# Token gather for the expert blocks of the mixture-of-experts phase issued one block earlier on the GpSimd queue, with the slot tables widened to match

A Trainium2 kernel in raw Bass, reviewed for correctness before it was run.

## The reference

~~~python
import numpy as np
import jax
import jax.numpy as jnp
def _softmax(x, axis=-1):
    return jax.nn.softmax(x, axis=axis)
def _gelu(x):
    return jax.nn.gelu(x, approximate=True)
def _silu(x):
    return jax.nn.silu(x)
def _sigmoid(x):
    return jax.nn.sigmoid(x)
def _layernorm(x, axis=-1, eps=1e-05):
    m = jnp.mean(x, axis=axis, keepdims=True)
    v = jnp.var(x, axis=axis, keepdims=True)
    return (x - m) / jnp.sqrt(v + eps)
def _scatter_add(tgt, idx, src, axis=0):
    return tgt.at[idx].add(src)
def _segment_sum(src, seg, n):
    return jax.ops.segment_sum(src, seg, n)
kernel_name = 'mk_gps_d1_gnn_r8_dbdb60'
def setup_inputs(seed: int=0):
    np.random.seed(seed)
    _w = jnp.asarray
    def _rec_inputs():
        import jax
        import jax.numpy as jnp
        _gk = jax.random.key(seed)
        x = -6.415e-05 + 1 * jax.random.normal(jax.random.fold_in(_gk, 1), (1250, 1024), jnp.float32)
        src = jax.random.randint(jax.random.fold_in(_gk, 2), (20000,), 0, 1250, jnp.int32)
        dst = jnp.minimum((1250 * jax.random.uniform(jax.random.fold_in(_gk, 3), (20000,)) ** 2.0).astype(jnp.int32), 9999)
        _o = jnp.argsort(dst, stable=True)
        src = src[_o]
        dst = dst[_o]
        return (x, src, dst)
    x, src, dst = _rec_inputs()
    def _L0_gnn_setup():
        import jax, jax.numpy as jnp
        import numpy as np
        NEG_SLOPE = 0.1
        EPS = 1e-05
        key = jax.random.key(seed)
        k1, k2, k3, k4, k5 = jax.random.split(key, 5)
        N, E, DIN, DOUT = (1250, 20000, 1024, 1024)
        x = jax.random.normal(k1, (N, DIN), dtype=jnp.float32)
        W = jax.random.normal(k2, (DIN, DOUT), dtype=jnp.float32) * 0.02
        a = jax.random.normal(k3, (1, 2 * DOUT), dtype=jnp.float32) * 0.02
        src = jax.random.randint(k4, (E,), 0, N, dtype=jnp.int64)
        dst = jax.random.randint(k5, (E,), 0, N, dtype=jnp.int64)
        return {'x': x, 'W': W, 'a': a, 'src': src, 'dst': dst}
    _L0_gnn_all = _L0_gnn_setup()
    _L0_gnn_in = {k: v for k, v in _L0_gnn_all.items() if k in ('W', 'a')}
    del _L0_gnn_all
    def _L0_mix_setup():
        import jax, jax.numpy as jnp
        import numpy as np
        B, N, D = (4, 512, 1024)
        key = jax.random.key(seed)
        kx, kql, kqr, kk, kv = jax.random.split(key, 5)
        std = 1.0 / D
        return {'x': jax.random.normal(kx, (B, N, D), dtype=jnp.float32), 'w_query_left': jax.random.normal(kql, (D, D), dtype=jnp.float32) * std, 'w_query_right': jax.random.normal(kqr, (D, D), dtype=jnp.float32) * std, 'w_key': jax.random.normal(kk, (D, D), dtype=jnp.float32) * std, 'w_value': jax.random.normal(kv, (D, D), dtype=jnp.float32) * std}
    _L0_mix_all = _L0_mix_setup()
    _L0_mix_in = {k: v for k, v in _L0_mix_all.items() if k in ('w_query_left', 'w_query_right', 'w_key', 'w_value')}
    del _L0_mix_all
    def _L0_ffn_setup():
        import jax, jax.numpy as jnp
        import numpy as np
        B, S, D, E, K = (4, 256, 1024, 8, 2)
        EPS, W_THRES, TEMP = (0.0001, 0.1, 1.0)
        key = jax.random.key(seed)
        k1, k2, k3, k4, k5 = jax.random.split(key, 5)
        x = jax.random.normal(k1, (B, S, D), dtype=jnp.float32)
        gate_W = jax.random.normal(k2, (D, E), dtype=jnp.float32) * 0.02
        gate_b = jnp.zeros((E,), dtype=jnp.float32)
        expert_W = jax.random.normal(k3, (E, D, D), dtype=jnp.float32) * 0.02
        expert_b = jnp.zeros((E, D), dtype=jnp.float32)
        return {'x': x, 'gate_W': gate_W, 'gate_b': gate_b, 'expert_W': expert_W, 'expert_b': expert_b}
    _L0_ffn_all = _L0_ffn_setup()
    _L0_ffn_in = {k: v for k, v in _L0_ffn_all.items() if k in ('gate_W', 'gate_b', 'expert_W', 'expert_b')}
    del _L0_ffn_all
    return {'x': x, 'src': src, 'dst': dst, 'L0_gnn_W': _L0_gnn_in['W'], 'L0_gnn_a': _L0_gnn_in['a'], 'L0_mix_w_query_left': _L0_mix_in['w_query_left'], 'L0_mix_w_query_right': _L0_mix_in['w_query_right'], 'L0_mix_w_key': _L0_mix_in['w_key'], 'L0_mix_w_value': _L0_mix_in['w_value'], 'L0_ffn_gate_W': _L0_ffn_in['gate_W'], 'L0_ffn_gate_b': _L0_ffn_in['gate_b'], 'L0_ffn_expert_W': _L0_ffn_in['expert_W'], 'L0_ffn_expert_b': _L0_ffn_in['expert_b']}
def reference(x, src, dst, L0_gnn_W, L0_gnn_a, L0_mix_w_query_left, L0_mix_w_query_right, L0_mix_w_key, L0_mix_w_value, L0_ffn_gate_W, L0_ffn_gate_b, L0_ffn_expert_W, L0_ffn_expert_b):
    import jax
    import jax.numpy as jnp
    def _L0_gnn_ref(x, W, a, src, dst):
        import jax, jax.numpy as jnp
        import numpy as np
        NEG_SLOPE = 0.1
        EPS = 1e-05
        N = x.shape[0]
        d = W.shape[1]
        h = x @ W
        a_l, a_r = (a[0, :d], a[0, d:])
        al = h @ a_l
        ar = h @ a_r
        e = jnp.exp(-jax.nn.leaky_relu(al[src] + ar[dst], negative_slope=NEG_SLOPE))
        rowsum = jax.ops.segment_sum(e, src, num_segments=N)
        h_prime = jax.ops.segment_sum(e[:, None] * h[dst], src, num_segments=N)
        h_prime = h_prime / (rowsum[:, None] + EPS)
        return jax.nn.elu(h_prime)
    def _L0_mix_ref(x, w_query_left, w_query_right, w_key, w_value):
        import jax, jax.numpy as jnp
        import numpy as np
        B, N, D = (4, 512, 1024)
        query_left = jnp.einsum('bnd,de->bne', x, w_query_left)
        query_right = jnp.einsum('bnd,de->bne', x, w_query_right)
        key = jnp.einsum('bnd,de->bne', x, w_key)
        value = jnp.einsum('bnd,de->bne', x, w_value)
        query = query_left * query_right
        kv_attn = jnp.einsum('bnd,bne->bde', key, value)
        linear_attn = jnp.einsum('bnd,bde->bne', query, kv_attn)
        return linear_attn
    def _L0_ffn_ref(x, gate_W, gate_b, expert_W, expert_b):
        import jax, jax.numpy as jnp
        import numpy as np
        B, S, D, E, K = (4, 256, 1024, 8, 2)
        EPS, W_THRES, TEMP = (0.0001, 0.1, 1.0)
        scores = jnp.maximum((x @ gate_W + gate_b) / TEMP, EPS)
        p = jax.nn.softmax(scores, axis=-1)
        _, topk_idx = jax.lax.top_k(p, K)
        topk_mask = jax.nn.one_hot(topk_idx, E, dtype=p.dtype).sum(-2) > 0
        w = jnp.maximum(p, W_THRES)
        w_gather = jnp.take_along_axis(w, topk_idx, axis=-1)
        total = jax.lax.stop_gradient(w_gather.sum(-1, keepdims=True))
        w = w / total
        comb = jnp.where(topk_mask, w, jnp.zeros_like(w))
        y = jnp.einsum('bsd,edf->bsef', x, expert_W) + expert_b
        out = jnp.einsum('bsef,bse->bsf', y, comb) / K
        return out
    xn = _layernorm(x, axis=-1)
    x = x + _L0_gnn_ref(xn, L0_gnn_W, L0_gnn_a, src, dst) + _L0_mix_ref(xn[None], L0_mix_w_query_left, L0_mix_w_query_right, L0_mix_w_key, L0_mix_w_value)[0]
    x = x + _L0_ffn_ref(_layernorm(x, axis=-1)[None], L0_ffn_gate_W, L0_ffn_gate_b, L0_ffn_expert_W, L0_ffn_expert_b)[0]
    return x
_drawn_inputs = setup_inputs
def setup_inputs(seed=0):
    import zlib
    import numpy as np
    out = dict(_drawn_inputs(seed))
    spreads = {'L0_ffn_gate_b': (0.0, 0.592), 'L0_ffn_expert_b': (0.0, 0.8)}
    factors = {'L0_mix_w_query_left': 8.0,
     'L0_mix_w_query_right': 8.0,
     'L0_mix_w_key': 8.0,
     'L0_mix_w_value': 8.0,
     'L0_gnn_a': 8.0}
    for name, (base, spread) in spreads.items():
        noise = np.random.default_rng([zlib.crc32(name.encode()), seed]).standard_normal(out[name].shape)
        drawn = base * np.exp(spread * noise) if base else spread * noise
        out[name] = jnp.asarray(drawn.astype(out[name].dtype))
    for name, factor in factors.items():
        out[name] = (out[name] * factor).astype(out[name].dtype)
    return out
~~~

## The kernel before

This version passed the check below.

Parts that the change does not touch are left out, as marked.

~~~python
from contextlib import ExitStack
import concourse.bass as bass
from concourse import mybir
def gps_layer(nc, x, src, dst, gnn_W, gnn_a, w_ql, w_qr, w_key, w_value, gate_W, gate_b, expert_W, expert_b, out):
    f32, f32r = mybir.dt.float32, mybir.dt.float32r
    f16, bf16, i32, i16 = mybir.dt.float16, mybir.dt.bfloat16, mybir.dt.int32, mybir.dt.int16
    ALU, ACT, AX = mybir.AluOpType, mybir.ActivationFunctionType, mybir.AxisListType
    P = 128
    N, D = x.shape
    E = src.shape[0]
    NE = expert_b.shape[0]
    NT = (N + P - 1) // P
    KB = D // P
    HALF = 512
    NH = D // HALF
    MB = HALF // P
    ROWS = [min(P, N - t * P) for t in range(NT)]
    EP = 125
    EC = E // EP
    assert EP * EC == E
    NB = 7
    CK = 4
    GE = CK * P
    NG = (E + NT * GE) // GE
    NG += NG % 2
    NC = NG * CK
    NW = (N + 3) // 4 * 4
    NEG_SLOPE, GNN_EPS, LN_EPS, GATE_EPS, W_THRES, TOPK = 0.1, 1e-5, 1e-5, 1e-4, 0.1, 2
    NBLK = (TOPK * N + NE * P) // P
    NSLOT = NBLK + 1
    AT_ONCE = 3
    F32_MAX = 3.4028234e38
    SCOLS = [(c, min(HALF, NW - c)) for c in range(0, NW, HALF)]
    base = (nc.sbuf_base + 31) // 32 * 32
    RING, BIG, ACC, RAW, QT, SMALL = 0, 16384, 36864, 47104, 49152, 52224
    ctx = ExitStack()
    with ctx:
        def at(name, word, shape, dt=f32):
            return nc.alloc_sbuf_tensor_at(name, shape, dt, offset=base + 4 * word)
        small_at = [SMALL]
        def small(name, shape, dt=f32):
            words = 1
            for s in shape[1:]:
                words *= s
            if dt == f16:
                words = (words + 1) // 2
            t = at(name, small_at[0], shape, dt)
            small_at[0] += (words + 7) // 8 * 8
            assert base + 4 * small_at[0] <= nc.sbuf_usable_end
            return t
        def sem(name):
            return ctx.enter_context(nc.semaphore(name))
        w_hi = [at(f"w_hi{s}", RING + 8192 * s, [P, KB, HALF], f32r) for s in range(2)]
        w_lo = [at(f"w_lo{s}", RING + 8192 * s + 4096, [P, KB, HALF], f32r) for s in range(2)]
        w_raw = at("w_raw", RAW, [P, 2, 2, HALF])
        acc = at("acc", ACC, [P, NT, D])
        xn_hi = at("xn_hi", BIG, [P, NT, D], f32r)
        xn_lo = at("xn_lo", BIG + 10240, [P, NT, D], f32r)
        UPPER = [sum(KB - i for i in range(m)) * P for m in range(KB)]
        NUP = UPPER[-1] + P
        LOWER = {}
        for m in range(KB):
            for n in range(m + 1, KB):
                LOWER[(n, m)] = len(LOWER) * P
        NLOW = len(LOWER) * P
        gu_hi = at("gu_hi", ACC, [P, NUP], f32r)
        gu_lo = at("gu_lo", ACC + NUP, [P, NUP], f32r)
        gl_hi = at("gl_hi", BIG, [P, NLOW], f32r)
        gl_lo = at("gl_lo", BIG + NLOW, [P, NLOW], f32r)
        T0 = BIG + 2 * NLOW
        t_hi = at("t_hi", T0, [P, KB, HALF], f32r)
        t_lo = at("t_lo", T0 + 4096, [P, KB, HALF], f32r)
        kv_out = at("kv_out", T0 + 8192, [P, 4, HALF])
        xt_hi = at("xt_hi", BIG, [P, KB, N], f32r)
        xt_lo = at("xt_lo", BIG + KB * N, [P, KB, N], f32r)
        qt_hi = at("qt_hi", QT, [P, 3, MB, P], f32r)
        qt_lo = at("qt_lo", QT + 1536, [P, 3, MB, P], f32r)
        a_bc = at("a_bc", QT, [P, 2 * D])
        a_junk = at("a_junk", QT + 2 * D, [P, D])
        h_hi = at("h_hi", BIG, [P, NT, D], f32r)
        h_lo = at("h_lo", BIG + 10240, [P, NT, D], f32r)
        cnt = at("cnt", RING, [P, NT, NW], i16)
        al_bc = at("al_bc", RING + 6400, [P, NT * P])
        hot_s = at("hot_s", QT, [P, CK, NW], f16)
        hot_d = at("hot_d", QT + 2560, [P, CK, P], f16)
        iota128 = at("iota128", QT + 2816, [P, P], f16)
        nodes16 = at("nodes16", RAW, [P, NT * P], f16)
        zeros16 = at("zeros16", QT + 2880, [P, P], f16)
        diag = at("diag", RAW + 640, [P, NT, P])
        R1 = RING + 8192
        src_i = at("src_i", R1, [P, EC], i32)
        dst_i = at("dst_i", R1 + 160, [P, EC], i32)
        tile_i = at("tile_i", R1 + 320, [P, EC], i32)
        pos_i = at("pos_i", R1 + 480, [P, EC], i32)
        tile_f = at("tile_f", R1 + 640, [P, EC])
        pos_f = at("pos_f", R1 + 800, [P, EC])
        in_tile = at("in_tile", R1 + 960, [P, NT, EC], f16)
        run = at("run", R1 + 1760, [P, NT, EC], f16)
        place = at("place", R1 + 2560, [P, NT, EC])
        tri = at("tri", R1 + 4160, [P, P])
        tiles10 = at("tiles10", R1 + 4288, [P, NT])
        ends = at("ends", R1 + 4368, [P, NT + 1])
        tot = at("tot", R1 + 4384, [P, NT])
        gb_i = at("gb_i", R1 + 4400, [P, NT], i32)
        gb_f = at("gb_f", R1 + 4416, [P, NT])
        gb_cum = at("gb_cum", R1 + 4432, [P, NT])
        place0 = at("place0", R1 + 4448, [P, NT])
        HS = 8
        hot_r = at("hot_r", QT, [P, HS, P], f16)
        hot_c = at("hot_c", QT + 512, [P, HS, 2, NC], f16)
        QE = QT + 512 + HS * NC
        pos_lo = at("pos_lo", QE, [P, EC])
        pos_hi = at("pos_hi", QE + 160, [P, EC])
        src1 = at("src1", QE + 320, [P, EC])
        dlo = at("dlo", QE + 480, [P, EC])
        iota16 = at("iota16", QE + 640, [P, NC], f16)
        assert QE + 640 + NC // 2 <= SMALL and NC >= P
        att = at("att", ACC, [P, 2, NT, P])
        att_hi = at("att_hi", ACC + 2560, [P, 2, NT, P], f32r)
        att_lo = at("att_lo", ACC + 5120, [P, 2, NT, P], f32r)
        hp = at("hp", ACC + 7680, [P, 2, D])
        mix_in = at("mix_in", RAW, [P, 2, D])
        x_in = at("x_in", QT, [P, 2, D])
        hneg = at("hneg", QT + 2 * D, [P, D])
        xn2 = at("xn2", RING + 7680, [P, 2, D])
        xg = at("xg", RING + 9728, [P, 2, KB, P])
        gw = at("gw", RING + 11776, [P, KB, NE])
        att_sum = at("att_sum", RING + 12000, [P, 2, P])
        att_part = at("att_part", RING + 12256, [P, NT // 2, P])
        assert NT == 10
        e_hi = [at("e_hi0", RING, [P, KB, D], f32r), at("e_hi1", BIG, [P, KB, D], f32r)]
        e_lo = [at("e_lo0", RING + KB * D, [P, KB, D], f32r), at("e_lo1", BIG + KB * D, [P, KB, D], f32r)]
        e_raw = [at(f"e_raw{k}", BIG + 2 * KB * D + k * D, [P, D]) for k in range(KB)]
        EX = BIG + 3 * KB * D
        gx = at("gx", EX, [P, D])
        lt_hi = at("lt_hi", EX + D, [P, KB, P], f32r)
        lt_lo = at("lt_lo", EX + 2 * D, [P, KB, P], f32r)
        y = at("y", EX + 3 * D, [P, D])
        bias = at("bias", EX + 4 * D, [P, 2, D])
        assert EX + 6 * D <= RAW
        res = at("res", SMALL - D, [P, D])
        G = RAW
        def gate(name, shape, dt=f32):
            nonlocal G
            words = 1
            for d in shape[1:]:
                words *= d
            if dt in (f16, bf16):
                words = (words + 1) // 2
            t = at(name, G, shape, dt)
            G += (words + 7) // 8 * 8
            assert G <= SMALL - D
            return t
        g_p = gate("g_p", [P, NT, NE])
        g_key = gate("g_key", [P, NT, NE])
        g_s2 = gate("g_s2", [P, NT, NE])
        g_one = gate("g_one", [P, NT, NE])
        g_two = gate("g_two", [P, NT, NE])
        g_mask = gate("g_mask", [P, NT, NE])
        g_in = gate("g_in", [P, NE, NT])
# ... lines 161 to 180 left out
        tok_r = gate("tok_r", [P, 2 * NT, P], f16)
        tok_c = gate("tok_c", [P, 2 * NT, NSLOT], f16)
        tok_s = gate("tok_s", [P, 2 * NT, NSLOT], bf16)
        tok_w = gate("tok_w", [P, 2 * NT, 3, NSLOT], bf16)
        w_part = gate("w_part", [P, 3, 2 * NT], bf16)
        w_rest = gate("w_rest", [P, 2 * NT])
        slot_f = gate("slot_f", [P, NSLOT])
        slot_e = gate("slot_e", [P, NSLOT])
        ident = small("ident", [P, P])
        ones = small("ones", [P, P])
# ... lines 191 to 207 left out
        bounds = small("bounds", [P, NE + 1], i32)
        tok_of = small("tok_of", [P, NSLOT], i32)
        row_of = small("row_of", [P, NSLOT], i32)
        w_slot = small("w_slot", [P, NSLOT])
        tok_now = small("tok_now", [P, 1], i32)
        row_now = small("row_now", [P, 1], i32)
# ... lines 214 to 216 left out
        ps = ctx.enter_context(nc.psum_tensor("ps", [P, 8, HALF], f32))
        kv_d = nc.dram_tensor("kv_d", (D, D), f32).ap()
        mix_d = nc.dram_tensor("mix_d", (N, D), f32).ap()
        xn2_d = nc.dram_tensor("xn2_d", (N, D), f32).ap()
        def half(w, h):
            return w.rearrange("(k p) n -> p k n", p=P)[:, :, h * HALF:(h + 1) * HALF]
        CH = [half(w_value, 0), half(w_key, 0), half(w_key, 1), half(w_value, 1), half(w_key, 0), half(w_key, 1),
              half(w_ql, 0), half(w_qr, 0), half(w_ql, 1), half(w_qr, 1), half(kv_d, 0), half(kv_d, 1),
              half(gnn_W, 0), half(gnn_W, 1)]
        C_KV, C_W, C_EXP = 10, 12, 14
        UNITS = 4
# ... lines 228 to 231 left out
        G_PIECES = []
# ... lines 233 to 239 left out
        LOW_KEYS = list(LOWER)
        LOW_BANKS = [LOW_KEYS[i:i + 4] for i in range(0, len(LOW_KEYS), 4)]
# ... lines 242 to 297 left out
        s_ehi, s_elo = sem("s_ehi"), sem("s_elo")
        s_gx, s_tok, s_tr, s_lhi, s_llo, s_mm, s_ye = (sem(n) for n in (
            "s_gx", "s_tok", "s_tr", "s_lhi", "s_llo", "s_mm", "s_ye"))
        s_passed = sem("s_passed")
        s_row, s_put, s_res, s_sum2, s_sc = sem("s_row"), sem("s_put"), sem("s_res"), sem("s_sum2"), sem("s_sc")
        s_chain = sem("s_chain")
# ... lines 304 to 311 left out
        GNN_END = gnn_job[NT - 1] + 3
# ... lines 313 to 318 left out
        def _(sp):
# ... lines 320 to 355 left out
                sp.dma_start(mix_d[t * P:t * P + ROWS[t], :], acc[0:ROWS[t], t, :]).then_inc(s_mixs, 16)
            sp.wait_ge(s_full, first["H0"])
            sp.wait_ge(s_tab_done, 1)
            sp.dma_start(a_bc[:, :], gnn_a.partition_broadcast(P)).then_inc(s_a, 16)
            while u < UNITS * C_EXP:
                load_unit(u)
                u += 1
            sp.wait_ge(s_mixs, 16 * NT)
            sp.wait_ge(s_cnt, NT)
            for t in range(NT + 1):
                if t < NT:
                    if t >= 2:
                        sp.wait_ge(s_x2s[t % 2], 16 * (t // 2))
                    sp.dma_start(mix_in[0:ROWS[t], t % 2, :], mix_d[t * P:t * P + ROWS[t], :]).then_inc(s_mx[t % 2], 16)
                    sp.dma_start(x_in[0:ROWS[t], t % 2, :], x[t * P:t * P + ROWS[t], :]).then_inc(s_mx[t % 2], 16)
                if t == 0:
                    sp.wait_ge(s_full, first["H1"] + NT)
                    sp.dma_start(gw[:, :, :], gate_W.rearrange("(k p) e -> p k e", p=P)).then_inc(s_gw, 16)
                    sp.dma_start(gb[:, :], gate_b.rearrange("(o e) -> o e", o=1).partition_broadcast(P)).then_inc(s_gw, 16)
                if t >= 1:
                    i = t - 1
                    sp.wait_ge(s_xn2, NT + i + 1)
                    sp.dma_start(xn2_d[i * P:i * P + ROWS[i], :], xn2[0:ROWS[i], i % 2, :]).then_inc(s_xn2d[i % 2], 16)
                    sp.dma_start(out[i * P:i * P + ROWS[i], :], x_in[0:ROWS[i], i % 2, :]).then_inc(s_x2s[i % 2], 16)
            def load_expert(e, running=None):
                for k in range(KB):
                    if running is not None and k == AT_ONCE:
                        sp.wait_ge(s_gx, first_block[running] * 16 + 32)
                    if e >= 1:
                        sp.wait_ge(s_elo, KB * (e - 1) + k + 1)
                    sp.dma_start(e_raw[k][:, :], expert_W[e, k * P:(k + 1) * P, :]).then_inc(s_er[k], 16)
            def load_bias(e):
                sp.dma_start(bias[:, e % 2, :], expert_b[e:e + 1, :].partition_broadcast(P)).then_inc(s_bias[e % 2], 16)
            sp.wait_ge(s_x2, NT)
            sp.wait_ge(s_full, GNN_END)
            load_expert(0)
            load_bias(0)
            load_bias(1)
            load_expert(1)
            sp.wait_ge(s_route, 1)
            first_block = [sp.value_load(bounds[0:1, e:e + 1], min_val=0, max_val=NBLK) for e in range(NE + 1)]
            for e in range(NE - 1):
                if e + 2 < NE:
                    load_expert(e + 2, running=e)
                if e >= 1:
                    sp.wait_ge(s_ye, first_block[e] * 2 + 2)
                    load_bias(e + 1)
            sp.wait_ge(s_sc, first_block[NE] * 16 + 16)
            sp.sem_inc(s_passed, 1)
            for i in range(2):
                sp.wait_ge(s_x2s[i], 16 * (NT // 2))
        @block.gpsimd
        def _(pool):
            nc.gpsimd.memset(ident[:, :], 0.0).then_inc(s_pool, 1)
            nc.gpsimd.memset(ones[:, :], 1.0).then_inc(s_const, 1)
            pool.wait_ge(s_pool, 1)
            nc.gpsimd.affine_select(out=ident[:, :], in_=ident[:, :], compare_op=ALU.not_equal, fill=1.0,
                                    base=0, pattern=[[-1, P]], channel_multiplier=1).then_inc(s_const, 1)
            nc.gpsimd.iota(rank[:, :], [[-1, NE]], base=NE, channel_multiplier=0,
                           allow_small_or_imprecise_dtypes=True).then_inc(s_const, 1)
            nc.gpsimd.memset(tri[:, :], 0.0).then_inc(s_pool, 1)
            pool.wait_ge(s_pool, 2)
            nc.gpsimd.affine_select(out=tri[:, :], in_=tri[:, :], compare_op=ALU.is_ge, fill=1.0,
                                    base=0, pattern=[[-1, P]], channel_multiplier=1).then_inc(s_tri, 1)
            nc.gpsimd.iota(tiles10[:, :], [[1, NT]], base=0, channel_multiplier=0,
                           allow_small_or_imprecise_dtypes=True).then_inc(s_tri, 1)
            nc.gpsimd.iota(iota16[:, :], [[1, NC]], base=0, channel_multiplier=0,
                           allow_small_or_imprecise_dtypes=True).then_inc(s_tri, 1)
            pool.wait_ge(s_wlo, UNITS * C_EXP)
            nc.gpsimd.iota(nodes16[:, :], [[1, NT * P]], base=1, channel_multiplier=0,
                           allow_small_or_imprecise_dtypes=True)
            pool.wait_ge(s_diag, NT)
            nc.gpsimd.memset(zeros16[:, :], 0.0)
            nc.gpsimd.iota(iota128[:, :], [[1, P]], base=0, channel_multiplier=0,
                           allow_small_or_imprecise_dtypes=True).then_inc(s_nodes, 1)
            nc.gpsimd.memset(hexp[:, :], -0.5).then_inc(s_pool, 1)
            pool.wait_ge(s_pool, 3)
            def sum_tiles(t):
                pool.wait_ge(s_att, t + 1)
                if t >= 2:
                    pool.wait_ge(s_full, gnn_job[t - 2] + 1)
                if t >= 1:
                    pool.wait_ge(s_sum, t)
                z, o, half_t = att[:, t % 2], att_sum[:, t % 2, :], NT // 2
                nc.gpsimd.tensor_tensor(att_part[:, :, :], z[:, 0:half_t, :], z[:, half_t:NT, :], ALU.add).then_inc(s_part, 1)
                pool.wait_ge(s_part, 3 * t + 1)
                nc.gpsimd.tensor_tensor(att_part[:, 0:2, :], att_part[:, 0:2, :], att_part[:, 2:4, :], ALU.add).then_inc(s_part, 1)
                pool.wait_ge(s_part, 3 * t + 2)
                nc.gpsimd.tensor_tensor(att_part[:, 0, :], att_part[:, 0, :], att_part[:, 1, :], ALU.add).then_inc(s_part, 1)
                pool.wait_ge(s_part, 3 * t + 3)
                nc.gpsimd.tensor_tensor(o, att_part[:, 0, :], att_part[:, 4, :], ALU.add).then_inc(s_sum, 1)
            sum_tiles(0)
            for t in range(NT + 2):
                if t >= 2:
                    pool.wait_ge(s_var, NT + t - 1)
                    nc.gpsimd.tensor_tensor(nt2[:, :], mv[:, 1:2], hexp[:, :], ALU.pow).then_inc(s_sd, 1)
                if t + 1 < NT:
                    sum_tiles(t + 1)
                if 1 <= t <= NT:
                    i = t - 1
                    pool.wait_ge(s_mx[i % 2], 32 * (i // 2 + 1))
                    v = x_in[0:ROWS[i], i % 2, :]
                    nc.gpsimd.tensor_tensor(v, v, mix_in[0:ROWS[i], i % 2, :], ALU.add).then_inc(s_xm, 1)
            pool.wait_ge(s_x2, NT)
            for i in range(2):
                pool.wait_ge(s_x2s[i], 16 * (NT // 2))
            nc.gpsimd.memset(tri2[:, :], 0.0).then_inc(s_pool, 1)
            pool.wait_ge(s_pool, 4)
            nc.gpsimd.affine_select(out=tri2[:, :], in_=tri2[:, :], compare_op=ALU.is_ge, fill=1.0,
                                    base=0, pattern=[[-1, P]], channel_multiplier=1).then_inc(s_tri2, 1)
            nc.gpsimd.iota(tok[:, :], [[P, NT]], base=0, channel_multiplier=1,
                           allow_small_or_imprecise_dtypes=True).then_inc(s_tri2, 1)
            nc.gpsimd.iota(io16[:, :], [[1, P]], base=0, channel_multiplier=0,
                           allow_small_or_imprecise_dtypes=True).then_inc(s_tri2, 1)
            pool.wait_ge(s_gate_used, NT)
            for k in range(KB):
                pool.wait_ge(s_ehi, k + 1)
                nc.gpsimd.tensor_tensor(e_lo[0][:, k, :], e_raw[k][:, :], e_hi[0][:, k, :].bitcast(f32),
                                        ALU.subtract).then_inc(s_elo, 1)
            pool.wait_ge(s_route, 1)
            for i in range(2):
                pool.wait_ge(s_xn2d[i], 16 * (NT // 2))
            first_block = [pool.value_load(bounds[0:1, e:e + 1], min_val=0, max_val=NBLK) for e in range(NE + 1)]
            def gather(i):
                nc.gpsimd.tensor_copy(tok_now[:, :], tok_of[:, bass.ds(i, 1)]).then_inc(s_tok, 1)
                pool.wait_ge(s_tok, i + 1)
                pool.sem_inc(s_passed, 1)
                nc.gpsimd.indirect_dma_start(out=gx[:, :], out_offset=None, in_=xn2_d,
                                             in_offset=bass.IndirectOffsetOnAxis(ap=tok_now[:, :], axis=0)).then_inc(s_gx, 16)
            gather(0)
            pool.wait_ge(s_wslot, 1)
            pool.dma_start(res[:, :], out[0:P, :]).then_inc(s_sc, 16)
            for e in range(NE):
                pool.wait_ge(s_sc, first_block[e] * 16 + 16)
                pool.sem_inc(s_passed, 1)
                with pool.Fori(first_block[e], first_block[e + 1]) as i:
                    nc.gpsimd.tensor_copy(row_now[:, :], row_of[:, bass.ds(i, 1)]).then_inc(s_row, 1)
                    pool.wait_ge(s_row, i + 1)
                    pool.sem_inc(s_passed, 1)
                    nc.gpsimd.indirect_dma_start(out=res[:, :], out_offset=None, in_=out,
                                                 in_offset=bass.IndirectOffsetOnAxis(ap=row_now[:, :], axis=0),
                                                 bounds_check=N - 1, oob_is_err=False).then_inc(s_res, 16)
                    pool.wait_ge(s_tr, i * 2 + 2)
                    gather(i + 1)
                    pool.wait_ge(s_ye, i * 2 + 3)
                    nc.gpsimd.tensor_copy(row_put[:, :], row_of[:, bass.ds(i, 1)]).then_inc(s_put, 1)
                    pool.wait_ge(s_put, i + 1)
                    pool.sem_inc(s_passed, 1)
                    pool.wait_ge(s_sum2, i + 1)
                    pool.sem_inc(s_passed, 1)
                    nc.gpsimd.indirect_dma_start(out=out, out_offset=bass.IndirectOffsetOnAxis(ap=row_put[:, :], axis=0),
                                                 in_=y[:, :], in_offset=None,
                                                 bounds_check=N - 1, oob_is_err=False).then_inc(s_sc, 16)
        @block.scalar
        def _(act):
            def split_hi(u):
                c, r = divmod(u, UNITS)
                act.wait_ge(s_raw[u % 2], 16 * (u // 2 + 1))
                if u == UNITS:
                    act.wait_ge(s_pos, 1)
                if c >= 2 and r == 0 and c in ring_free:
                    act.wait_ge(s_full, ring_free[c])
                nc.scalar.copy(w_hi[c % 2][:, 2 * r:2 * r + 2, :], w_raw[:, u % 2]).then_inc(s_whi, 1)
            def evac(n, dst_ap, rows=P, cols=HALF):
                act.wait_ge(s_full, n + 1)
                i = nc.scalar.copy(dst_ap, ps[0:rows, n % NB, 0:cols])
                if owner[n] == "act":
                    i.then_inc(s_free_act, 1)
                else:
                    i.then_inc(s_hi, 1)
            act.wait_ge(s_const, 3)
            for t in range(NT + 1):
                if t < NT:
                    act.wait_ge(s_var, t + 1)
                    nc.scalar.activation(sdx[0:ROWS[t], t % 2:t % 2 + 1], mvx[0:ROWS[t], t % 2, 1:2], ACT.Sqrt).then_inc(s_sd, 1)
                if t >= 1:
                    act.wait_ge(s_xn, t)
                    nc.scalar.copy(xn_hi[0:ROWS[t - 1], t - 1, :], acc[0:ROWS[t - 1], t - 1, :]).then_inc(s_xhi, 1)
            u = 0
            for i, (m, lo, w) in enumerate(G_PIECES):
                off = UPPER[m] + lo - m * P
                evac(first["G"] + i, gu_hi[:, off:off + w], cols=w)
                if i == NB - 1:
                    for _ in range(UNITS):
                        split_hi(u)
                        u += 1
            for i, keys in enumerate(LOW_BANKS):
                evac(first["LOW"] + 2 * i, gl_hi[:, LOWER[keys[0]]:LOWER[keys[0]] + len(keys) * P], cols=len(keys) * P)
            for h in range(NH):
                for m in range(KB):
                    if h == 1 and m == 0:
                        act.wait_ge(s_full, first["KV0"] + KB)
                    evac(first[f"T{h}"] + m, t_hi[:, m, :])
                    if KB - UNITS <= m:
                        split_hi(u)
                        u += 1
                for m in range(KB):
                    n = first[f"KV{h}"] + m
                    act.wait_ge(s_full, n + 1)
                    split_hi(u)
                    u += 1
            for m in range(4):
                act.wait_ge(s_kvs[m], 16 * 2 * NH)
            for t in range(NT):
                for g in range(2):
                    w = ROWS[t]
                    n = first["XT"] + 2 * t + g
                    act.wait_ge(s_full, n + 1)
                    nc.scalar.copy(xt_hi[:, MB * g:MB * g + MB, t * P:t * P + w],
                                   ps[:, n % NB, :].rearrange("p (b c) -> p b c", c=P)[:, :, 0:w]).then_inc(s_hi, 1)
            for h in range(NH):
                for t in range(NT):
                    evac(first[f"QL{h}"] + t, acc[0:ROWS[t], t, h * HALF:(h + 1) * HALF], rows=ROWS[t])
                    if t < UNITS:
                        split_hi(u)
                        u += 1
                for t in range(NT):
                    if t < UNITS:
                        act.wait_ge(s_full, first[f"QR{h}"] + t + 1)
                        split_hi(u)
                        u += 1
            for t in range(NT):
                for g in range(2):
                    n, q = qt_job(t, g), 2 * t + g
                    if q >= 3:
                        act.wait_ge(s_full, mix_job((q - 3) // 2, 1) + 1)
                    act.wait_ge(s_full, n + 1)
                    w = ROWS[t]
                    nc.scalar.copy(qt_hi[:, q % 3, :, 0:w],
                                   ps[:, n % NB, :].rearrange("p (b c) -> p b c", c=P)[:, :, 0:w]).then_inc(s_hi, 1)
                if t == 0:
                    for _ in range(UNITS):
                        split_hi(u)
                        u += 1
            for _ in range(UNITS):
                split_hi(u)
                u += 1
            for h in range(NH):
                for t in range(NT):
                    act.wait_ge(s_mixs, 16 * NT)
                    evac(first[f"H{h}"] + t, acc[0:ROWS[t], t, h * HALF:(h + 1) * HALF], rows=ROWS[t])
                    if h == 0 and t < UNITS:
                        split_hi(u)
                        u += 1
            for i, (c, w) in enumerate(SCOLS):
                w = min(HALF, NT * P - c)
                evac(first["AL"] + i, al_bc[:, c:c + w], cols=w)
            for t in range(NT):
                act.wait_ge(s_free_act, released(first["H1"] + t)[1])
                nc.scalar.copy(h_hi[0:ROWS[t], t, :], acc[0:ROWS[t], t, :]).then_inc(s_hhi, 1)
            for t in range(NT):
                if t == NT - 1:
                    act.wait_ge(s_z, 1)
                    nc.scalar.activation(att[:, 0], att[:, 0], ACT.Exp, scale=-1.0).then_inc(s_e, 1)
                act.wait_ge(s_counted, t + 1)
                nc.scalar.copy(cnt[:, t, :], ps[:, 3 * (t % 2):3 * (t % 2) + 3, :].rearrange("p b c -> p (b c)")[:, 0:NW]).then_inc(s_cnt, 1)
            for t in range(NT + 4):
                if t < NT:
                    act.wait_ge(s_att, t + 1)
                    if t >= 2:
                        act.wait_ge(s_full, gnn_job[t - 2] + 3)
                    nc.scalar.copy(att_hi[:, t % 2], att[:, t % 2]).then_inc(s_atthi, 1)
                if 2 <= t < NT + 2:
                    i = t - 2
                    w = ROWS[i]
                    act.wait_ge(s_rsum, i + 1)
                    if i >= 1:
                        act.wait_ge(s_x2, i)
                    for h in range(NH):
                        n = gnn_job[i] + 1 + h
                        act.wait_ge(s_full, n + 1)
                        c = slice(h * HALF, (h + 1) * HALF)
                        nc.scalar.activation(hneg[0:w, c], ps[0:w, n % NB, :], ACT.Exp, scale=rsum[0:w, i:i + 1])
                        nc.scalar.activation(hp[0:w, i % 2, c], ps[0:w, n % NB, :], ACT.Copy, bias=1.0,
                                             scale=rsum[0:w, i:i + 1]).then_inc(s_free_act, 1)
                if t + 1 < NT:
                    act.wait_ge(s_z, t + 2)
                    v = att[:, (t + 1) % 2]
                    nc.scalar.activation(v, v, ACT.Exp, scale=-1.0).then_inc(s_e, 1)
                if t >= 4:
                    i = t - 4
                    w = ROWS[i]
                    if i >= 2:
                        act.wait_ge(s_gate_used, i - 1)
# ... lines 640 to 648 left out
            def block_hi(i, g):
                act.wait_ge(s_tr, i * 2 + (g + 1))
                nc.scalar.copy(lt_hi[:, MB * g:MB * g + MB, :],
                               ps[:, 4 + g, :].rearrange("p (b c) -> p b c", c=P)).then_inc(s_lhi, 1)
# ... lines 653 to 656 left out
            act.wait_ge(s_route, 1)
            first_block = [act.value_load(bounds[0:1, e:e + 1], min_val=0, max_val=NBLK) for e in range(NE + 1)]
            for g in range(2):
                block_hi(0, g)
            for e in range(NE):
                if e + 1 < NE:
                    if e >= 1:
                        act.wait_ge(s_mm, first_block[e] * 3)
                    expert_hi(e + 1)
                with act.Fori(first_block[e], first_block[e + 1]) as i:
                    act.wait_ge(s_mm, i * 3 + 1)
                    block_hi(i + 1, 0)
# ... lines 669 to 671 left out
        def _(dve):
# ... lines 673 to 718 left out
            V = nc.vector
# ... lines 720 to 953 left out
            S = sc[:, :, :]
# ... lines 955 to 1001 left out
            for c in range(2):
                C2 = slice(c * NT, (c + 1) * NT)
                V.tensor_tensor(tok_r[:, C2, :], io16[:, :].unsqueeze(1).to_broadcast([P, NT, P]),
                                p_lo[:, c, :].unsqueeze(2).to_broadcast([P, NT, P]), ALU.is_equal)
                link(V.tensor_tensor(tok_s[:, C2, :], io16[:, 0:NSLOT].unsqueeze(1).to_broadcast([P, NT, NSLOT]),
                                     p_hi[:, c, :].unsqueeze(2).to_broadcast([P, NT, NSLOT]), ALU.is_equal))
                V.tensor_tensor(tok_c[:, C2, :], tok_s[:, C2, :], tokv[:, :].unsqueeze(2).to_broadcast([P, NT, NSLOT]),
                                ALU.mult).then_inc(s_toks, 1)
            dve.wait_ge(s_tokp, 1)
            link(V.tensor_scalar(slot_f[:, :], ps[:, 7, 0:NSLOT], -1.0, None, ALU.add))
            V.tensor_scalar(tok_of[:, :], slot_f[:, :], 0.0, None, ALU.max).then_inc(s_route, 1)
            dve.sem_inc(s_ye, 2)
            def expert_lo(e):
                for k in range(KB):
# ... lines 1016 to 1041 left out
            for j in range(3):
                last = V.tensor_tensor(tok_w[:, :, j, :], tok_s[:, :, :],
                                       w_part[:, j, :].unsqueeze(2).to_broadcast([P, 2 * NT, NSLOT]), ALU.mult)
            last.then_inc(s_wtab, 1)
            link(V.tensor_scalar(slot_e[:, :], slot_f[:, :], 0.0, 8192.0, ALU.is_lt, ALU.mult))
# ... lines 1047 to 1049 left out
            dve.wait_ge(s_wsum, 1)
            V.tensor_reduce(w_slot[:, :], ps[:, 7, 0:3 * NSLOT].rearrange("p (j s) -> p s j", j=3), AX.X, ALU.add).then_inc(s_wslot, 1)
            first_block = [dve.value_load(bounds[0:1, e:e + 1], min_val=0, max_val=NBLK) for e in range(NE + 1)]
            for e in range(NE):
                if e + 1 < NE:
                    expert_lo(e + 1)
                dve.wait_ge(s_bias[e % 2], 16 * (e // 2 + 1))
                with dve.Fori(first_block[e], first_block[e + 1]) as i:
                    block_lo(i + 1, 0)
                    dve.wait_ge(s_sc, i * 16 + 16)
# ... lines 1060 to 1069 left out
        def _(pe):
# ... lines 1071 to 1209 left out
            pe.wait_ge(s_nodes, 1)
            pe.sem_inc(s_hot_used, CK)
            for t in range(NT):
                a = 3 * (t % 2)
# ... lines 1214 to 1268 left out
            for c in range(2):
                pe.wait_ge(s_toks, c + 1)
                for t in range(NT):
                    last = nc.tensor.matmul(ps[:, 7, 0:NSLOT], tok_r[:, c * NT + t, :], tok_c[:, c * NT + t, :],
                                            start=(t + c == 0), stop=(t == NT - 1 and c == 1))
            last.then_inc(s_tokp, 1)
            def block_transposes(g):
                for b in range(MB):
                    k = MB * g + b
                    last = nc.tensor.transpose(ps[:, 4 + g, b * P:(b + 1) * P], gx[:, k * P:(k + 1) * P], ident[:, :])
                last.then_inc(s_tr, 1)
            pe.wait_ge(s_route, 1)
            first_block = [pe.value_load(bounds[0:1, e:e + 1], min_val=0, max_val=NBLK) for e in range(NE + 1)]
            pe.wait_ge(s_gx, 16)
            for g in range(2):
                block_transposes(g)
            pe.wait_ge(s_wtab, 1)
            for c in range(2 * NT):
                last = nc.tensor.matmul(ps[:, 7, 0:3 * NSLOT], tok_r[:, c, :], tok_w[:, c, :, :].rearrange("p a b -> p (a b)"),
                                        start=(c == 0), stop=(c == 2 * NT - 1))
            last.then_inc(s_wsum, 1)
            for e in range(NE):
                pe.wait_ge(s_elo, KB * (e + 1))
                with pe.Fori(first_block[e], first_block[e + 1]) as i:
                    for g in range(2):
                        pe.wait_ge(s_llo, i * 2 + (g + 1))
# ... lines 1295 to 1303 left out
                        if g == 0:
                            pe.wait_ge(s_gx, i * 16 + 32)
                            pe.wait_ge(s_llo, i * 2 + 2)
                            for b in range(2):
                                block_transposes(b)
_INS = ["x", "src", "dst", "L0_gnn_W", "L0_gnn_a", "L0_mix_w_query_left", "L0_mix_w_query_right", "L0_mix_w_key",
        "L0_mix_w_value", "L0_ffn_gate_W", "L0_ffn_gate_b", "L0_ffn_expert_W", "L0_ffn_expert_b"]
def kernel(**inputs):
# ... lines 1312 to 1316 left out
    for name in _INS:
        a = np.ascontiguousarray(inputs[name])
        arrays["in_" + name] = a
        args.append(nc.dram_tensor("in_" + name, a.shape, mybir.dt.from_np(a.dtype), kind="ExternalInput").ap())
    y = nc.dram_tensor("out_0", inputs["x"].shape, mybir.dt.float32, kind="ExternalOutput").ap()
# ... lines 1322 to 1325 left out
~~~

## The change

The expert loop gathers 128 token rows per block into `gx`, and TensorE transposes them one block ahead of the matmuls. This version issues the gather two blocks ahead of the block being scattered, as soon as the transposes of the next block have emptied `gx`, so that TensorE finds its rows ready. A second gather is primed before the loop, the slot tables get one more column for the extra look-ahead, and GpSimd drains the last unused gather at the end.

~~~diff
--- before.py
+++ after.py
@@ -26,9 +26,9 @@
     NC = NG * CK
     NW = (N + 3) // 4 * 4
     NEG_SLOPE, GNN_EPS, LN_EPS, GATE_EPS, W_THRES, TOPK = 0.1, 1e-5, 1e-5, 1e-4, 0.1, 2
     NBLK = (TOPK * N + NE * P) // P
-    NSLOT = NBLK + 1
+    NSLOT = NBLK + 2
     AT_ONCE = 3
     F32_MAX = 3.4028234e38
     SCOLS = [(c, min(HALF, NW - c)) for c in range(0, NW, HALF)]
     base = (nc.sbuf_base + 31) // 32 * 32
@@ -482,8 +482,10 @@
                 pool.sem_inc(s_passed, 1)
                 nc.gpsimd.indirect_dma_start(out=gx[:, :], out_offset=None, in_=xn2_d,
                                              in_offset=bass.IndirectOffsetOnAxis(ap=tok_now[:, :], axis=0)).then_inc(s_gx, 16)
             gather(0)
+            pool.wait_ge(s_tr, 2)
+            gather(1)
             pool.wait_ge(s_wslot, 1)
             pool.dma_start(res[:, :], out[0:P, :]).then_inc(s_sc, 16)
             for e in range(NE):
                 pool.wait_ge(s_sc, first_block[e] * 16 + 16)
@@ -494,19 +496,22 @@
                     pool.sem_inc(s_passed, 1)
                     nc.gpsimd.indirect_dma_start(out=res[:, :], out_offset=None, in_=out,
                                                  in_offset=bass.IndirectOffsetOnAxis(ap=row_now[:, :], axis=0),
                                                  bounds_check=N - 1, oob_is_err=False).then_inc(s_res, 16)
-                    pool.wait_ge(s_tr, i * 2 + 2)
-                    gather(i + 1)
+                    pool.wait_ge(s_tr, i * 2 + 4)
+                    gather(i + 2)
                     pool.wait_ge(s_ye, i * 2 + 3)
+                    pool.sem_inc(s_passed, 1)
                     nc.gpsimd.tensor_copy(row_put[:, :], row_of[:, bass.ds(i, 1)]).then_inc(s_put, 1)
                     pool.wait_ge(s_put, i + 1)
                     pool.sem_inc(s_passed, 1)
                     pool.wait_ge(s_sum2, i + 1)
                     pool.sem_inc(s_passed, 1)
                     nc.gpsimd.indirect_dma_start(out=out, out_offset=bass.IndirectOffsetOnAxis(ap=row_put[:, :], axis=0),
                                                  in_=y[:, :], in_offset=None,
                                                  bounds_check=N - 1, oob_is_err=False).then_inc(s_sc, 16)
+            pool.wait_ge(s_gx, first_block[NE] * 16 + 32)
+            pool.sem_inc(s_passed, 1)
         @block.scalar
         def _(act):
             def split_hi(u):
                 c, r = divmod(u, UNITS)
~~~

## The check

The check is the build for the chip, then a run in the instruction-level simulator with its race detector on. The run must end, and the outputs must be finite and agree with the reference within bounds. The ways it can end:

A. it passes
B. a data race: two accesses to the same memory (SBUF, PSUM or DRAM) that nothing orders, a PSUM bank conflict among them
C. a semaphore race: a wait that different increments can meet, or an increment or clear that is not ordered with a wait and can change what the wait sees
D. deadlock or hang: instructions wait on each other for ever, whether the build finds the cycle, the simulator stops, or the run times out
E. NaN or inf turns up in an output or on the way
F. wrong values: finite, but they differ from the reference by more than the check allows
G. a read of memory that was never written or still holds another tile's data, or an access out of bounds
H. the build refuses the kernel: no space, an operand or instruction that the hardware rules do not allow, or a check of the builder such as low-precision accumulation
I. the chip stops the program with an error

## The review, before the run

**Gather counts on `s_gx`.** `gather(j)` brings `s_gx` to 16(j+1). TensorE in trip i waits `pe.wait_ge(s_gx, i * 16 + 32)`, which is gather i+1. That gather is now issued in trip i-1, or before the loop for i = 0. With B blocks in all, the gathers run 0..B+1, so the final value is 16(B+2). The new tail waits for exactly that with `first_block[NE] * 16 + 32`. Each gather is issued only after transposes that themselves followed the previous gather, so two gathers never share the semaphore in flight.

**`gx` reuse.** `gather(i + 2)` overwrites rows i+1. The wait `pool.wait_ge(s_tr, i * 2 + 4)` matches: two increments come before the loop and two per trip, so 2i+4 means both halves of block i+1 are transposed. For the primed `gather(1)`, `s_tr >= 2` means block 0 has been read. Safe.

**`tok_now` reuse.** The copy that rewrites it follows the same `s_tr` wait. TensorE reached that point only after `s_gx` showed the previous gather complete. `s_tok` goes to i+3 on `gather(i + 2)`, and the calls run 0, 1, 2, ... without a gap across experts.

**Deadlock before the loop.** GpSimd waits `s_tr >= 2` ahead of `s_wslot`. TensorE needs only `s_route` and `s_gx >= 16` for these transposes, and it does them before `s_wtab`. There is no cycle.

**Deadlock in the loop.** GpSimd trip i needs the transposes of block i+1. These need gather i+1 (already issued), `s_llo >= 2i+2` (block i's low halves) and the first-half matmuls of trip i. None of these should need scatter i. The old code already depended on this point: VectorE runs `block_lo(i + 1, 0)` before the work that raises `s_ye` to 2i+3, and GpSimd waits for that value. Each expert's trips are the same on every engine that loops, since all run from `first_block[e]` to `first_block[e + 1]`.

**SP pacing.** `sp.wait_ge(s_gx, first_block[running] * 16 + 32)` is now met earlier. Reuse of `e_raw` is still guarded by `s_elo`, so only timing shifts.

**`row_put`, `res`, `y`.** Their waits are unchanged. `s_ye >= 2i+3` implies VectorE passed `s_sc >= 16i+16`, so scatter i-1 has finished reading `row_put`. The extra `s_passed` increment is never waited on.

**Index range.** NBLK = (2500 + 1024) // 128 = 27, and at most 27 blocks can occur. The highest gathered column is 28, and NSLOT is now 29. The unused column matches no pair, so the matmul gives 0, `slot_f` is -1, and `tok_of` clamps to 0. That is a valid row which nobody consumes. `tok_of` is written over all NSLOT columns, so there is no uninitialised read.

**PSUM and operands.** Bank 7 holds 29, later 87, fp32 columns, well under 512. Odd 16-bit rows start slices at 58-byte multiples. The Trainium skill's SBUF page asks only for element alignment, so these matmul and VectorE operands are legal.

**Space.** This place deserves the least trust. `small` tables of 28 or 29 words both round to 32, so nothing moves there. In `gate`, `tok_c` and `tok_s` go from 280 to 296 words each and `tok_w` from 840 to 872, 64 words more in total. The region from RAW to SMALL - D is 4096 words. The visible entries sum to 3424 after the change, leaving 672 for the omitted definitions. Those seem to be mostly 8- to 24-word tables, plus `io16` at 64, perhaps `tri2` at 128 and a few of 80. If they total between 673 and 736 words, `assert G <= SMALL - D` fires. They probably fit, though the listing does not prove it. An overflow would be caught by the assert and could not silently run into `res`.

**Numerics.** The same rows are gathered, multiplied and scattered in the same order.

Chances: A 0.82, B 0.04, C 0.02, D 0.03, E 0.01, F 0.01, G 0.01, H 0.05, I 0.01.

Forecast: A

## The result

The version passed the check.

## An earlier try

An earlier version of this change deadlocked:

~~~text
DeadlockException: Deadlock detected!
simulate(): machine quiescent with 7 timeline(s) still parked — deadlock:
  core 0 I-11316: parked on SemWait { wait: SyncWait { sync_type: semaphore, id: 188, ant_name: Some("s_gx"), wait_mode: sem_ge_reg, wait_value: None, wait_reg: Some("PE_tmp_11313") }, receive_overhead_ns: 12 }
  core 0 I-11962: parked on SemWait { wait: SyncWait { sync_type: semaphore, id: 190, ant_name: Some("s_tr"), wait_mode: sem_ge_reg, wait_value: None, wait_reg: Some("Pool_tmp_1039") }, receive_overhead_ns: 8 }
  core 0 I-12096: parked on DeviceAcquire { device: Engine { engine: DVE, component: WAIT_STAGE }, role: OTHER, parts: DeviceParts { mask: 65535, mode: 0 } }
  core 0 I-2269: parked on SemWait { wait: SyncWait { sync_type: semaphore, id: 190, ant_name: Some("s_tr"), wait_mode: sem_ge_reg, wait_value: None, wait_reg: Some("Activation_tmp_2266") }, receive_overhead_ns: 8 }
  core 0 I-2271: parked on DeviceAcquire { device: Engine { engine: Activation, component: WAIT_STAGE }, role: OTHER, parts: DeviceParts { mask: 65535, mode: 0 } }
[cut]
~~~

From that version to this one:

~~~diff
--- before.py
+++ after.py
@@ -21,19 +21,19 @@
     NB = 7
     CK = 4
     GE = CK * P
     NG = (E + NT * GE) // GE
     NG += NG % 2
     NC = NG * CK
     NW = (N + 3) // 4 * 4
     NEG_SLOPE, GNN_EPS, LN_EPS, GATE_EPS, W_THRES, TOPK = 0.1, 1e-5, 1e-5, 1e-4, 0.1, 2
     NBLK = (TOPK * N + NE * P) // P
-    NSLOT = NBLK + 1
+    NSLOT = NBLK + 2
     AT_ONCE = 3
     F32_MAX = 3.4028234e38
     SCOLS = [(c, min(HALF, NW - c)) for c in range(0, NW, HALF)]
     base = (nc.sbuf_base + 31) // 32 * 32
     RING, BIG, ACC, RAW, QT, SMALL = 0, 16384, 36864, 47104, 49152, 52224
     ctx = ExitStack()
     with ctx:
         def at(name, word, shape, dt=f32):
             return nc.alloc_sbuf_tensor_at(name, shape, dt, offset=base + 4 * word)
@@ -477,42 +477,46 @@
                 pool.wait_ge(s_xn2d[i], 16 * (NT // 2))
             first_block = [pool.value_load(bounds[0:1, e:e + 1], min_val=0, max_val=NBLK) for e in range(NE + 1)]
             def gather(i):
                 nc.gpsimd.tensor_copy(tok_now[:, :], tok_of[:, bass.ds(i, 1)]).then_inc(s_tok, 1)
                 pool.wait_ge(s_tok, i + 1)
                 pool.sem_inc(s_passed, 1)
                 nc.gpsimd.indirect_dma_start(out=gx[:, :], out_offset=None, in_=xn2_d,
                                              in_offset=bass.IndirectOffsetOnAxis(ap=tok_now[:, :], axis=0)).then_inc(s_gx, 16)
             gather(0)
+            pool.wait_ge(s_tr, 2)
+            gather(1)
             pool.wait_ge(s_wslot, 1)
             pool.dma_start(res[:, :], out[0:P, :]).then_inc(s_sc, 16)
             for e in range(NE):
                 pool.wait_ge(s_sc, first_block[e] * 16 + 16)
                 pool.sem_inc(s_passed, 1)
                 with pool.Fori(first_block[e], first_block[e + 1]) as i:
                     nc.gpsimd.tensor_copy(row_now[:, :], row_of[:, bass.ds(i, 1)]).then_inc(s_row, 1)
                     pool.wait_ge(s_row, i + 1)
                     pool.sem_inc(s_passed, 1)
                     nc.gpsimd.indirect_dma_start(out=res[:, :], out_offset=None, in_=out,
                                                  in_offset=bass.IndirectOffsetOnAxis(ap=row_now[:, :], axis=0),
                                                  bounds_check=N - 1, oob_is_err=False).then_inc(s_res, 16)
                     pool.wait_ge(s_tr, i * 2 + 4)
-                    gather(i + 1)
+                    gather(i + 2)
                     pool.wait_ge(s_ye, i * 2 + 3)
                     pool.sem_inc(s_passed, 1)
                     nc.gpsimd.tensor_copy(row_put[:, :], row_of[:, bass.ds(i, 1)]).then_inc(s_put, 1)
                     pool.wait_ge(s_put, i + 1)
                     pool.sem_inc(s_passed, 1)
                     pool.wait_ge(s_sum2, i + 1)
                     pool.sem_inc(s_passed, 1)
                     nc.gpsimd.indirect_dma_start(out=out, out_offset=bass.IndirectOffsetOnAxis(ap=row_put[:, :], axis=0),
                                                  in_=y[:, :], in_offset=None,
                                                  bounds_check=N - 1, oob_is_err=False).then_inc(s_sc, 16)
+            pool.wait_ge(s_gx, first_block[NE] * 16 + 32)
+            pool.sem_inc(s_passed, 1)
         @block.scalar
         def _(act):
             def split_hi(u):
                 c, r = divmod(u, UNITS)
                 act.wait_ge(s_raw[u % 2], 16 * (u // 2 + 1))
                 if u == UNITS:
                     act.wait_ge(s_pos, 1)
                 if c >= 2 and r == 0 and c in ring_free:
                     act.wait_ge(s_full, ring_free[c])
~~~

## Which parts matter

Each of these was run through the same check:

- the change without its part at lines 486 to 486 (from `pool.wait_ge(s_wslot, 1)`) of the kernel before: deadlocked ("DeadlockException: Deadlock detected! / simulate(): machine quiescent with 7 timeline(s) still parked — deadlock: /   core 0 I-11338: parked on SemWait { wait: SyncWait { sync_type: semaphore, id: 188, ant_name: Some("s_gx"), wait_mode: sem_ge_reg, wait_value: None, wait_reg: Some("PE_tmp_11335") }, receive_overhead_ns: 12 }")
- the change without its part at lines 498 to 501 (from `pool.wait_ge(s_tr, i * 2 + 2)`) of the kernel before: failed with a data race ("RaceCondition: Single-core race (core 0) / READ(tok_now_192) without proper synchronization with prior op WRITE(tok_now_192) which is Pool instruction #97, but this READ is only synchronized with Pool instructions through #95. / Prior Instruction I-1049 :  PL TensorCopy out=[dt.int32@tok_now_192_set:[[1, 128], [1, 1]]] in=[dt.int32@tok_of_189_set:R[Pool_tmp_1052][[29, 128], [1, 1]]]  update:S[s_tok]++1")
- the change without its part at lines 509 to 509 (from `@block.scalar`) of the kernel before: passed the check

## Why

**Row supply and the transposes.** In trip i TensorE waits `pe.wait_ge(s_gx, i * 16 + 32)`, and its `block_transposes` come after that wait. The wait needs gathers 0 to i+1 to have landed. GpSimd in trip i waits `pool.wait_ge(s_tr, i * 2 + 4)`, and its `gather(i + 2)` comes after. That wait needs block i+1 transposed.

The two do not block each other because gather i+1 lies earlier in GpSimd's code. For i = 0 it is the primed `gather(1)`, and afterwards it is the gather of the trip before.

Two runs confirm this from the failing side. The earlier try had `pool.wait_ge(s_tr, i * 2 + 4)` followed by `gather(i + 1)`, with `gather(0)` alone primed. At i = 0, `s_gx` stands at 16 and TensorE wants 32. `s_tr` stands at 2 and GpSimd wants 4, and the gather TensorE needs lies behind that wait. The tool shows the PE wait parked on `s_gx`, and a Pool wait and an Activation wait parked on `s_tr`. The Activation wait fits `block_hi(i + 1, 0)`, which waits for the same transposes.

Leaving out only the primed gather also deadlocked. The tool line printed is again the PE wait on `s_gx`. The loop's first gather again sits behind `s_tr >= 4`, while `s_gx` is still 16.

**`tok_now` and `s_tok`.** Inside `gather(i)`, `pool.wait_ge(s_tok, i + 1)` covers the copy just issued only if the calls run 0, 1, 2, ... once each. They do: two before the loop, then `gather(i + 2)` per trip.

The run with the loop part left out shows the slip. It primes `gather(1)` and then calls `gather(i + 1)`, so index 1 comes twice. The second call's copy raises `s_tok` to 3, while its wait asks for 2 and is already met. The indirect DMA's read of `tok_now` is then not ordered after that copy. The tool reports a READ of `tok_now_192` that is synchronized with Pool instructions only through #95, against the write that is Pool instruction #97. The Trainium skill's "GPSIMD Engine Reference" says consecutive Pool instructions are no barrier between the Q7 cores, so program order does not replace this wait.

**`gx`.** `gather(i + 2)` overwrites block i+1's rows, and `s_tr >= 2i+4` means both transpose groups have read them. The old value 2i+2 beside `gather(i + 2)` would let the overwrite come early (not run).

**One gather in flight.** `s_tr >= 2i+4` also implies that TensorE had passed `s_gx >= 16i+32`. The previous gather was therefore complete, and no other gather's increments can fill a count.

**Index range.** There are at most NBLK = 3524 // 128 = 27 blocks, so the last gather reads column 28 at most. `NSLOT = NBLK + 2` gives columns 0 to 28. With `NBLK + 1`, column 28 would lie outside `tok_of` if all 27 blocks occur (not run). The wider tables fit, since the build went through.

**Final wait.** B blocks make B+2 gathers, so `first_block[NE] * 16 + 32` is reached exactly. The run without this part passed, so this check does not need it.

**Not settled.** No run isolates the added `pool.sem_inc(s_passed, 1)` after the `s_ye` wait. It was left out only together with the loop's two other lines, and the earlier try already had it. Nor is the wider `NSLOT` isolated, or the block count for this input shown.

## On a chip

No run on a chip is shown. The order of the transposes after their rows rests on full completion counts of `s_gx`, which the Trainium skill's "DMA: Bandwidth & Descriptors" says mean that the data has landed, so that chain is of the right kind for hardware. Nothing shown tells whether the earlier gather saves time, or whether a kernel ending without the final `s_gx` wait would be harmless there.

## The review in hindsight

The forecast was right. Two steps decided it. The first paired `s_tr >= 2i+4` with a gather i+1 "already issued", which is what the earlier try and the run without the primed gather lacked. The second was the line "the calls run 0, 1, 2, ... without a gap across experts", whose failure is the `tok_now` race in the other run.

The review named the `gate` region as the place of least trust. With some definitions left out, its count could not close that doubt, and the build has now closed it.

One small gap is real. The review placed gather i+1 "before the loop for i = 0" and called it "already issued", but it did not write out the i = 0 cycle that the primed `gather(1)` removes. Without that gather `s_gx` stands at 16 against 32 and `s_tr` at 2 against 4, and the run without it deadlocked. The review also did not say whether the tail wait was needed, and the run without it passed.

## What to carry to other kernels

When a producer is moved one step further ahead in a loop, move at least three things together: the wait that frees its buffer, the index it produces, and one more primed call before the loop. Here moving the wait without the extra call made the first trip a cycle, and adding the call without moving the index repeated one. Where a helper waits for a count computed from its index, check that the calls use each index exactly once and in order, because a repeated index leaves a wait that is already met and can so leave a race. Count the first trip with real semaphore values, and count the last look-ahead against the table's width.
